# A change to a kernel

A Trainium2 kernel in raw Bass for eight cores. Each change is traced through the code before it is run; then its result is given, and at the end why.

## The inputs

From the reference program:

~~~python
kernel_name = 'mk_dlrm_tower_d1_rec_r8_507c0c'
~~~

The reference program's inputs, by name, type and shape, before any split over the cores:

~~~text
r_dense_x: float32 [2048, 128]
ids: int32 [2048, 26]
tbl_0: float32 [1000, 128]
tbl_1: float32 [1250, 128]
tbl_2: float32 [125000, 128]
tbl_3: float32 [1250, 128]
tbl_4: float32 [1000, 128]
tbl_5: float32 [1250, 128]
tbl_6: float32 [12500, 128]
tbl_7: float32 [1250, 128]
tbl_8: float32 [12500, 128]
tbl_9: float32 [12500, 128]
tbl_10: float32 [12500, 128]
tbl_11: float32 [12500, 128]
tbl_12: float32 [1000, 128]
tbl_13: float32 [1250, 128]
tbl_14: float32 [12500, 128]
tbl_15: float32 [1250, 128]
tbl_16: float32 [1250, 128]
tbl_17: float32 [1000, 128]
tbl_18: float32 [1000, 128]
tbl_19: float32 [12500, 128]
tbl_20: float32 [12500, 128]
tbl_21: float32 [1000, 128]
tbl_22: float32 [1250, 128]
tbl_23: float32 [1250, 128]
tbl_24: float32 [1250, 128]
tbl_25: float32 [1000, 128]
W_top1: float32 [479, 512]
b_top1: float32 [512]
W_top2: float32 [512, 256]
b_top2: float32 [256]
W_top3: float32 [256, 1]
~~~

## The kernel

This version passes the check below.

~~~python
from contextlib import ExitStack
import concourse.bass as bass
from concourse import mybir
F32 = mybir.dt.float32
F32R = mybir.dt.float32r
F16 = mybir.dt.float16
I32 = mybir.dt.int32
ALU = mybir.AluOpType
ACT = mybir.ActivationFunctionType
P = 128
NCORES = 8
NTILE = 2
BLK = NTILE * P
H1, H2 = 512, 256
NH1, NH2 = H1 // P, H2 // P
ROWS = (1000, 1250, 125000, 1250, 1000, 1250, 12500, 1250, 12500, 12500, 12500, 12500, 1000,
        1250, 12500, 1250, 1250, 1000, 1000, 12500, 12500, 1000, 1250, 1250, 1250, 1000)
NF = len(ROWS)
NHOT = 10
HOT = sorted(range(NF), key=lambda f: (ROWS[f], f))[:NHOT]
COLD = [f for f in range(NF) if f not in HOT]
NCOLD = len(COLD)
ORDER = [NF] + COLD + HOT
PITCH = 32
NCH = [-(-ROWS[f] // P) for f in HOT]
CH0 = [sum(NCH[:t]) for t in range(NHOT + 1)]
LOADS = [[0], [1], [2, 3, 4], [5, 6, 7], [8, 9]]
LOAD_OF = {t: n for n, ts in enumerate(LOADS) for t in ts}
PAIR = 2
NPAIR_HOT = NHOT // PAIR
assert NHOT % PAIR == 0
NSPLIT = 3
SPLIT_CH = max(NCH)
NPLACE = 2
PER_BANK = 4
NGROUP = NCOLD // PER_BANK
assert NCOLD % PER_BANK == 0
QUAD = 32
NQ = P // QUAD
SLOT = 64
PER_ZBANK = 512 // SLOT
NZBANK = QUAD // PER_ZBANK
NPART = 2
PART = QUAD // NPART
DOTS = NF
assert 2 * DOTS <= SLOT
NDIRECT = 4
FIRST_DIRECT = NF + 1 - NQ * NDIRECT
NREST = FIRST_DIRECT - 1
assert NREST * NREST <= P
REST, DENSE = NDIRECT, NDIRECT + 1
NSTEP = NDIRECT + 2
NPAIR = NF * (NF + 1) // 2
def direct_feature(j, k):
    return FIRST_DIRECT + NDIRECT * j + k
EARLY = [("O", 0), ("O", 1), ("T", 0, 0), ("O", 2), ("T", 0, 1), ("O", 3), ("T", 0, 2), ("O", 4), ("O", 5),
         ("T", 0, 3), ("O", 6), ("T", 1, 0), ("O", 7), ("T", 1, 1), ("O", 8), ("O", 9)]
LATE = [("T", 1, 2), ("T", 1, 3)]
FILLS = EARLY + LATE
NEARLY = len(EARLY)
FILL_OF = [FILLS.index(("O", t)) for t in range(NHOT)]
ONES_ROW, SIGN_ROW = NHOT, 32
SPREAD_ROWS = SIGN_ROW + NHOT
assert ONES_ROW < SIGN_ROW
def members(g):
    return range(PER_BANK * g, PER_BANK * (g + 1))
def pair_tables(j):
    return range(PAIR * j, PAIR * (j + 1))
def hot_runs(j):
    runs, at = [], 0
    for c in range(max(NCH[t] for t in pair_tables(j))):
        ts = [t for t in pair_tables(j) if c < NCH[t]]
        runs.append((c, ts, at))
        at += len(ts)
    return runs
def cols(s):
    return slice(P * s, P * (s + 1))
def laid_out(**widths):
    at, parts = 0, {}
    for name, width in widths.items():
        parts[name] = slice(at, at + width)
        at += width
    return parts, at
EARLY_PARTS, EARLY_WIDTH = laid_out(ident=P, dense_t=BLK)
WEIGHT_PARTS, WEIGHT_WIDTH = laid_out(w1=NSTEP * H1 - H1, w2=NH1 * H2, w3=NH2, b1=NH1, b2=NH2, w1_dense=H1)
SPREAD_PARTS, SPREAD_WIDTH = laid_out(ids=BLK + 2, weights=NHOT * P // 2)
def last_fill(s):
    return max(n for n, f in enumerate(FILLS) if f[0] == "O" or f[1] == s) + 1
def build(nc, d, cold_tables, out):
    with ExitStack() as ctx:
        def sb(name, shape, dt=F32):
            return ctx.enter_context(nc.sbuf_tensor(name, shape, dt))
        def psum(name):
            return ctx.enter_context(nc.psum_tensor(name, [P, 512], F32))
        def sem(name):
            return ctx.enter_context(nc.semaphore(name))
        ids_lim = sb("ids_lim", [P, NTILE + 2, NCOLD], I32)
        ids_neg = sb("ids_neg", [P, NTILE, NCOLD], I32)
        ids_ok = sb("ids_ok", [P, NTILE, NCOLD], I32)
        hot_load = sb("hot_load_sb", [SPREAD_ROWS, SPREAD_WIDTH], I32)
        hot_lim = hot_load[0:NHOT, SPREAD_PARTS["ids"]]
        spread = hot_load[:, SPREAD_PARTS["weights"]].bitcast(F16).rearrange("r (t p) -> r t p", p=P)
        hot_ids = sb("hot_ids", [SPREAD_ROWS, BLK], F16)
        behind = sb("behind", [P, NHOT, BLK], F16)
        emb = [sb(f"emb{s}", [P, NCOLD, P]) for s in range(NTILE)]
        embT = sb("embT", [P, BLK, PITCH])
        raw = sb("raw", [P, CH0[NHOT], P])
        tab_hi = [sb(f"tab_hi{k}", [P, SPLIT_CH, P], F32R) for k in range(NSPLIT)]
        tab_lo = [sb(f"tab_lo{k}", [P, SPLIT_CH, P], F32R) for k in range(NSPLIT)]
        hot = [sb(f"hot{k}", [P, BLK * max(sum(NCH[t] for t in pair_tables(j)) for j in range(k, NPAIR_HOT, NPLACE))],
                  F32R) for k in range(NPLACE)]
        rest = [emb[s][0:NREST, 0:NREST, :] for s in range(NTILE)]
        early_sb = sb("early_sb", [P, EARLY_WIDTH])
        ident_sb, dense_t = (early_sb[:, EARLY_PARTS[name]] for name in ("ident", "dense_t"))
        z = sb("z", [P, DENSE, BLK])
        weights_sb = sb("weights_sb", [P, WEIGHT_WIDTH])
        w1_sb, w2_sb, w3_sb, b1_sb, b2_sb, w1_dense = (weights_sb[:, WEIGHT_PARTS[name]] for name in
                                                       ("w1", "w2", "w3", "b1", "b2", "w1_dense"))
        w1_sb = w1_sb.rearrange("p (k h) -> p k h", h=H1)
        w2_sb = w2_sb.rearrange("p (m h) -> p m h", h=H2)
        h1 = sb("h1", [P, NH1, BLK])
        h2 = sb("h2", [P, NH2, BLK])
        y = sb("y", [1, BLK])
        tp = [psum(f"tp{k}") for k in range(2)]
        hp = [psum(f"hp{k}") for k in range(2)]
        dots = ctx.enter_context(nc.psum_tensor("dots", [P, QUAD, SLOT], F32))
        zp = [dots[:, PER_ZBANK * k:PER_ZBANK * (k + 1), :].rearrange("p i g -> p (i g)") for k in range(NZBANK)]
        spread_bank = zp + [hp[1]]
        assert NPAIR_HOT <= len(spread_bank)
        def fill_bank(n):
            return (tp + hp)[n % 4] if n < NEARLY else tp[n % 2]
        def layer_bank(s, m):
            return ((hp + tp)[m] if s == 0 else zp[m])[:, 0:P]
        def second_bank(s, n):
            return (hp, tp)[s][n][:, 0:P]
        def out_bank(s):
            return (hp, tp)[s][0][0:1, 0:P]
        def dot_slots(i0, n):
            return dots[:, i0:i0 + n, 0:2 * DOTS].rearrange("p i (e g) -> p i e g", g=DOTS)
        ids_in = sem("ids_in")
        hot_in = sem("hot_in")
        early_in = sem("early_in")
        weights_in = sem("weights_in")
        tables_in = [sem(f"tables_in{n}") for n in range(len(LOADS))]
        dense_put = sem("dense_put")
        pad_zero = sem("pad_zero")
        hot_cleared = sem("hot_cleared")
        clamped = sem("clamped")
        hot_clamped = sem("hot_clamped")
        ids_spread = sem("ids_spread")
        behind_ready = sem("behind_ready")
        table_hi = sem("table_hi")
        table_lo = sem("table_lo")
        hot_made = sem("hot_made")
        gathered = [[sem(f"gathered{s}_{g}") for g in range(NGROUP)] for s in range(NTILE)]
        filled = sem("filled")
        emptied = sem("emptied")
        interacted = [sem(f"interacted{s}") for s in range(NTILE)]
        dots_by_vector = [sem(f"dots_by_vector{s}") for s in range(NTILE)]
        dots_by_scalar = [sem(f"dots_by_scalar{s}") for s in range(NTILE)]
        rest_by_vector = [sem(f"rest_by_vector{s}") for s in range(NTILE)]
        rest_by_scalar = [sem(f"rest_by_scalar{s}") for s in range(NTILE)]
        rest_in = [sem(f"rest_in{s}") for s in range(NTILE)]
        h1_full = [sem(f"h1_full{s}") for s in range(NTILE)]
        h1_ready = [sem(f"h1_ready{s}") for s in range(NTILE)]
        h2_full = [sem(f"h2_full{s}") for s in range(NTILE)]
        h2_ready = [sem(f"h2_ready{s}") for s in range(NTILE)]
        y_full = [sem(f"y_full{s}") for s in range(NTILE)]
        y_ready = sem("y_ready")
        stored = sem("stored")
        def hot_chunk(t, c):
            j = t // PAIR
            at = next(at + ts.index(t) for chunk, ts, at in hot_runs(j) if chunk == c)
            return hot[j % NPLACE][:, BLK * at:BLK * (at + 1)]
        def raw_of(t):
            return raw[:, CH0[t]:CH0[t + 1], :]
        block = ctx.enter_context(nc.Block())
        @block.sync
        def _(sp):
            def load_tables(n):
                chunks = slice(CH0[LOADS[n][0]], CH0[LOADS[n][-1] + 1])
                sp.dma_start(raw[:, chunks, :], d["hot_tables"][:, chunks, :]).then_inc(tables_in[n], 16)
            sp.dma_start(ids_lim[:], d["ids_cold"]).then_inc(ids_in, 16)
            load_tables(0)
            load_tables(1)
            sp.dma_start(early_sb[:], d["early"]).then_inc(early_in, 16)
            for n in range(2, len(LOADS)):
                load_tables(n)
            sp.dma_start(weights_sb[:], d["weights"]).then_inc(weights_in, 16)
            for s in range(NTILE):
                sp.wait_ge(rest_by_vector[s], NPART)
                sp.wait_ge(rest_by_scalar[s], NPART)
                sp.dma_start(z[0:NREST * NREST, REST, cols(s)], rest[s]).then_inc(rest_in[s], 16)
            sp.wait_ge(y_ready, NTILE)
            sp.dma_start(out, y[:]).then_inc(stored, 16)
            sp.wait_ge(stored, 16)
        @block.gpsimd
        def _(pool):
            nc.gpsimd.memset(embT[:, :, NF + 1:PITCH], 0.0).then_inc(pad_zero, 1)
            pool.wait_ge(clamped, 3)
            for s in range(NTILE):
                for n in range(NCOLD):
                    nc.gpsimd.indirect_dma_start(
                        emb[s][:, n, :], None, cold_tables[n],
                        bass.IndirectOffsetOnAxis(ids_ok[:, s, n:n + 1], 0),
                    ).then_inc(gathered[s][n // PER_BANK], 16)
        def place(copy, s, part, quadrants, rest_done, direct_done):
            for c in quadrants:
                row = QUAD * c + PART * part
                last = copy(rest[s][:, :, row:row + PART],
                            dot_slots(PART * part, PART)[QUAD * c:QUAD * c + NREST, :, c % 2, 0:NREST
                                                         ].rearrange("a i b -> a b i"))
            last.then_inc(rest_done, 1)
            for c in quadrants:
                row = P * s + QUAD * c + PART * part
                for j in range(NQ):
                    b = direct_feature(j, 0) - 1
                    last = copy(z[QUAD * j:QUAD * (j + 1), 0:NDIRECT, row:row + PART],
                                dot_slots(PART * part, PART)[QUAD * c:QUAD * (c + 1), :, c % 2, b:b + NDIRECT
                                                             ].rearrange("a i b -> a b i"))
            last.then_inc(direct_done, 1)
        @block.scalar
        def _(act):
            act.dma_start(hot_load[:], d["hot_load"]).then_inc(hot_in, 16)
            def keep_behind(j):
                act.wait_ge(ids_spread, j + 1)
                nc.scalar.copy(behind[:, PAIR * j:PAIR * (j + 1), :],
                               spread_bank[j][:].rearrange("p (t b) -> p t b", b=BLK)).then_inc(behind_ready, 1)
            def make_high(t):
                act.wait_ge(tables_in[LOAD_OF[t]], 16)
                if t >= NSPLIT:
                    act.wait_ge(filled, FILL_OF[t - NSPLIT] + 1)
                nc.scalar.copy(tab_hi[t % NSPLIT][:, 0:NCH[t], :], raw_of(t)).then_inc(table_hi, 1)
            def empty(n):
                act.wait_ge(filled, n + 1)
                bank = fill_bank(n)
                if FILLS[n][0] == "O":
                    nc.scalar.copy(embT[:, :, 1 + NCOLD + FILLS[n][1]], bank[:, 0:BLK]).then_inc(emptied, 1)
                else:
                    _, s, g = FILLS[n]
                    m = members(g)
                    nc.scalar.copy(embT[:, cols(s), 1 + m[0]:2 + m[-1]].rearrange("d b f -> d f b"),
                                   bank[:, 0:P * len(m)].rearrange("d (f b) -> d f b", b=P)).then_inc(emptied, 1)
            def place_dots(s, part):
                act.wait_ge(interacted[s], part + 1)
                place(nc.scalar.copy, s, part, (2, 3), rest_by_scalar[s], dots_by_scalar[s])
            def relu_first(s, m):
                act.wait_ge(h1_full[s], m + 1)
                nc.scalar.activation(h1[:, m, cols(s)], layer_bank(s, m), ACT.Relu, bias=b1_sb[:, m:m + 1]
                                     ).then_inc(h1_ready[s], 1)
            def relu_second(s):
                for n in range(NH2):
                    act.wait_ge(h2_full[s], n + 1)
                    nc.scalar.activation(h2[:, n, cols(s)], second_bank(s, n), ACT.Relu, bias=b2_sb[:, n:n + 1]
                                         ).then_inc(h2_ready[s], 1)
            def output(s):
                act.wait_ge(y_full[s], 1)
                nc.scalar.copy(y[:, cols(s)], out_bank(s)).then_inc(y_ready, 1)
            for j in range(NPAIR_HOT):
                keep_behind(j)
            rounded = 0
            for n in range(NEARLY):
                while rounded < min(NHOT, NSPLIT) and FILL_OF[rounded] - 1 <= n:
                    make_high(rounded)
                    rounded += 1
                empty(n)
                if rounded >= NSPLIT and rounded < NHOT and n >= FILL_OF[rounded - NSPLIT]:
                    make_high(rounded)
                    rounded += 1
            for part in range(NPART):
                place_dots(0, part)
            for n in range(NEARLY, len(FILLS)):
                empty(n)
            for part in range(NPART):
                place_dots(1, part)
            act.wait_ge(weights_in, 16)
            for m in range(NH1):
                relu_first(0, m)
            for m in range(NH1):
                relu_first(1, m)
                if m == 1:
                    relu_second(0)
            output(0)
            relu_second(1)
            output(1)
        @block.vector
        def _(dve):
            nc.vector.memset(hot_ids[:], 1.0).then_inc(hot_cleared, 1)
            dve.wait_ge(ids_in, 16)
            ids_raw = ids_lim[:, 0:NTILE, :]
            rows, top = (ids_lim[:, NTILE + k:NTILE + k + 1, :].broadcast_to([P, NTILE, NCOLD]) for k in range(2))
            nc.vector.scalar_tensor_tensor(out=ids_neg[:], in0=ids_raw, scalar=0, in1=rows,
                                           op0=ALU.is_lt, op1=ALU.mult).then_inc(clamped, 1)
            dve.wait_ge(clamped, 1)
            nc.vector.tensor_tensor(ids_neg[:], ids_raw, ids_neg[:], ALU.add).then_inc(clamped, 1)
            dve.wait_ge(clamped, 2)
            nc.vector.scalar_tensor_tensor(out=ids_ok[:], in0=ids_neg[:], scalar=0, in1=top,
                                           op0=ALU.max, op1=ALU.min).then_inc(clamped, 1)
            dve.wait_ge(hot_in, 16)
            dve.wait_ge(hot_cleared, 1)
            hot_raw, hot_least, hot_top = hot_lim[:, 0:BLK], hot_lim[:, BLK:BLK + 1], hot_lim[:, BLK + 1:BLK + 2]
            nc.vector.tensor_scalar(hot_ids[0:NHOT, :], hot_raw, hot_least, hot_top, ALU.max, ALU.min)
            nc.vector.tensor_scalar(hot_ids[SIGN_ROW:SPREAD_ROWS, :], hot_raw, 0, None, ALU.is_lt
                                    ).then_inc(hot_clamped, 1)
            def make_hot(j):
                dve.wait_ge(behind_ready, j + 1)
                if j >= NPLACE:
                    dve.wait_ge(filled, FILL_OF[PAIR * (j - NPLACE) + PAIR - 1] + 1)
                for c, ts, at in hot_runs(j):
                    last = nc.vector.tensor_scalar(
                        hot[j % NPLACE][:, BLK * at:BLK * (at + len(ts))].rearrange("p (t b) -> p t b", b=BLK),
                        behind[:, ts[0]:ts[-1] + 1, :], float(c), None, ALU.is_equal)
                last.then_inc(hot_made, 1)
            def make_low(t):
                dve.wait_ge(table_hi, t + 1)
                if t >= NSPLIT:
                    dve.wait_ge(filled, FILL_OF[t - NSPLIT] + 1)
                half = NCH[t] // 2
                for c in (slice(0, half), slice(half, NCH[t])):
                    last = nc.vector.tensor_tensor(tab_lo[t % NSPLIT][:, c, :], raw_of(t)[:, c, :],
                                                   tab_hi[t % NSPLIT][:, c, :].bitcast(F32), ALU.subtract)
                last.then_inc(table_lo, 1)
            for j in range(NPAIR_HOT):
                make_hot(j)
                if j == 1:
                    dve.wait_ge(early_in, 16)
                    for s in range(NTILE):
                        nc.vector.tensor_copy(embT[:, cols(s), 0].rearrange("d (h i e) -> d h e i", h=2, e=2),
                                              dense_t[:, cols(s)].rearrange("d (h e i) -> d h e i", h=2, e=2)
                                              ).then_inc(dense_put, 1)
                for t in pair_tables(j):
                    make_low(t)
            for s in range(NTILE):
                for part in range(NPART):
                    dve.wait_ge(interacted[s], part + 1)
                    place(nc.vector.tensor_copy, s, part, (0, 1), rest_by_vector[s], dots_by_vector[s])
        @block.tensor
        def _(pe):
            pe.wait_ge(hot_in, 16)
            pe.wait_ge(hot_clamped, 1)
            for t in range(NHOT):
                j, k = divmod(t, PAIR)
                last = nc.tensor.matmul(spread_bank[j][:, BLK * k:BLK * (k + 1)], spread[:, t, :], hot_ids[:],
                                        start=True, stop=True)
                if k == PAIR - 1:
                    last.then_inc(ids_spread, 1)
            def fill(n):
                bank = fill_bank(n)
                if FILLS[n][0] == "O":
                    t = FILLS[n][1]
                    pe.wait_ge(hot_made, t // PAIR + 1)
                    pe.wait_ge(table_lo, t + 1)
                else:
                    _, s, g = FILLS[n]
                    pe.wait_ge(gathered[s][g], 16 * PER_BANK)
                before = [e for e in range(n) if fill_bank(e) is bank]
                if before:
                    pe.wait_ge(emptied, before[-1] + 1)
                if FILLS[n][0] == "O":
                    for c in range(NCH[t]):
                        nc.tensor.matmul(bank[:, 0:BLK], tab_hi[t % NSPLIT][:, c, :], hot_chunk(t, c),
                                         start=(c == 0), stop=False)
                        last = nc.tensor.matmul(bank[:, 0:BLK], tab_lo[t % NSPLIT][:, c, :], hot_chunk(t, c),
                                                start=False, stop=(c == NCH[t] - 1))
                else:
                    for k, m in enumerate(members(g)):
                        last = nc.tensor.transpose(bank[:, P * k:P * (k + 1)], emb[s][:, m, :], ident_sb)
                last.then_inc(filled, 1)
            def interact(s, part):
                if part == 0:
                    pe.wait_ge(emptied, last_fill(s))
                    pe.wait_ge(dense_put, s + 1)
                if s > 0:
                    pe.wait_ge(dots_by_vector[s - 1], part + 1)
                    pe.wait_ge(dots_by_scalar[s - 1], part + 1)
                for i in range(PART * part, PART * (part + 1)):
                    for h in range(2):
                        b = P * s + 2 * QUAD * h + 2 * i
                        last = nc.tensor.matmul(
                            dot_slots(i, 1)[2 * QUAD * h:2 * QUAD * (h + 1), 0, :, :],
                            embT[:, b:b + 2, :].rearrange("d e f -> d (e f)"), embT[:, b:b + 2, 1:NF + 1],
                            start=True, stop=True)
                last.then_inc(interacted[s], 1)
            def first_layer(s, m):
                columns = slice(P * m, P * (m + 1))
                nc.tensor.matmul(layer_bank(s, m), w1_dense[:, columns], dense_t[:, cols(s)], start=True, stop=False)
                for k in range(NDIRECT):
                    nc.tensor.matmul(layer_bank(s, m), w1_sb[:, k, columns], z[:, k, cols(s)],
                                     start=False, stop=False)
                pe.wait_ge(rest_in[s], 16)
                nc.tensor.matmul(layer_bank(s, m), w1_sb[0:NREST * NREST, REST, columns],
                                 z[0:NREST * NREST, REST, cols(s)], start=False, stop=True).then_inc(h1_full[s], 1)
            def second_layer(s):
                for n in range(NH2):
                    for m in range(NH1):
                        pe.wait_ge(h1_ready[s], m + 1)
                        last = nc.tensor.matmul(second_bank(s, n), w2_sb[:, m, P * n:P * (n + 1)], h1[:, m, cols(s)],
                                                start=(m == 0), stop=(m == NH1 - 1))
                    last.then_inc(h2_full[s], 1)
            def output(s):
                pe.wait_ge(h2_ready[s], NH2)
                for n in range(NH2):
                    last = nc.tensor.matmul(out_bank(s), w3_sb[:, n:n + 1], h2[:, n, cols(s)],
                                            start=(n == 0), stop=(n == NH2 - 1))
                last.then_inc(y_full[s], 1)
            pe.wait_ge(early_in, 16)
            for n in range(NEARLY):
                if n == 3:
                    pe.wait_ge(behind_ready, NPAIR_HOT)
                fill(n)
            pe.wait_ge(pad_zero, 1)
            for part in range(NPART):
                interact(0, part)
            for n in range(NEARLY, len(FILLS)):
                fill(n)
            for part in range(NPART):
                interact(1, part)
            pe.wait_ge(weights_in, 16)
            for m in range(NH1):
                first_layer(0, m)
            pe.wait_ge(dots_by_vector[1], NPART)
            pe.wait_ge(dots_by_scalar[1], NPART)
            first_layer(1, 0)
            first_layer(1, 1)
            second_layer(0)
            first_layer(1, 2)
            output(0)
            first_layer(1, 3)
            second_layer(1)
            output(1)
def pair_row(f, g):
    return f * (2 * NF + 1 - f) // 2 + g - f - 1
def kernel(**inputs):
    import numpy as np
    import concourse.bacc as bacc
    from concourse.bass_utils import run_bass_kernel_spmd
    ids = np.asarray(inputs["ids"])
    dense = np.asarray(inputs["r_dense_x"])
    batch = ids.shape[0]
    assert batch == NCORES * BLK
    w1 = np.asarray(inputs["W_top1"])
    w1_laid = np.zeros((DENSE, P, H1), w1.dtype)
    for j in range(NQ):
        for k in range(NDIRECT):
            b = direct_feature(j, k)
            for a in range(b):
                w1_laid[k, QUAD * j + a] = w1[pair_row(*sorted((ORDER[a], ORDER[b])))]
    for b in range(1, NREST + 1):
        for a in range(b):
            w1_laid[REST, NREST * a + b - 1] = w1[pair_row(*sorted((ORDER[a], ORDER[b])))]
    spread = np.zeros((SPREAD_ROWS, NHOT, P), np.float16)
    for t in range(NHOT):
        spread[t, t] = 1
        spread[ONES_ROW, t] = -NCH[t] * np.arange(P)
        spread[SIGN_ROW + t, t] = ROWS[HOT[t]]
    limit = np.broadcast_to(np.array([[ROWS[f] for f in COLD], [ROWS[f] - 1 for f in COLD]], np.int32), (P, 2, NCOLD))
    hot_limit = np.array([[-ROWS[f], ROWS[f] - 1] for f in HOT], np.int32)
    def whole(parts, width, **arrays):
        laid = np.zeros((P, width), np.float32)
        for name, part in parts.items():
            if name in arrays:
                laid[:, part] = arrays[name]
        return laid
    hot_tables = np.zeros((P, CH0[NHOT], P), np.float32)
    for t, f in enumerate(HOT):
        padded = np.zeros((P * NCH[t], P), np.float32)
        padded[:ROWS[f]] = inputs[f"tbl_{f}"]
        hot_tables[:, CH0[t]:CH0[t + 1]] = padded.reshape(P, NCH[t], P)
    same = {
        "hot_tables": hot_tables,
        "weights": whole(
            WEIGHT_PARTS, WEIGHT_WIDTH,
            w1=w1_laid.transpose(1, 0, 2).reshape(P, -1), w1_dense=w1[NPAIR:],
            w2=np.asarray(inputs["W_top2"]).reshape(NH1, P, H2).transpose(1, 0, 2).reshape(P, -1),
            w3=np.asarray(inputs["W_top3"]).reshape(NH2, P).T,
            b1=np.asarray(inputs["b_top1"]).reshape(NH1, P).T, b2=np.asarray(inputs["b_top2"]).reshape(NH2, P).T),
    }
    for f in COLD:
        same[f"tbl_{f}"] = np.ascontiguousarray(inputs[f"tbl_{f}"])
    in_maps = []
    for core in range(NCORES):
        mine = slice(BLK * core, BLK * (core + 1))
        cold = ids[mine][:, COLD].reshape(NTILE, P, NCOLD).transpose(1, 0, 2)
        hot_load = np.zeros((SPREAD_ROWS, SPREAD_WIDTH), np.int32)
        hot_load[0:NHOT, SPREAD_PARTS["ids"]] = np.concatenate([ids[mine][:, HOT].T, hot_limit], axis=1)
        hot_load[:, SPREAD_PARTS["weights"]] = spread.reshape(SPREAD_ROWS, -1).view(np.int32)
        dense_t = dense[mine].reshape(NTILE, 2, QUAD, 2, P).transpose(4, 0, 1, 3, 2).reshape(P, BLK)
        in_maps.append({
            "ids_cold": np.ascontiguousarray(np.concatenate([cold, limit], axis=1)),
            "hot_load": hot_load,
            "early": whole(EARLY_PARTS, EARLY_WIDTH, ident=np.eye(P), dense_t=dense_t),
            **same,
        })
    nc = bacc.Bacc("TRN2", target_bir_lowering=False, num_devices=NCORES)
    d = {name: nc.dram_tensor(name, a.shape, mybir.dt.from_np(a.dtype), kind="ExternalInput").ap()
         for name, a in in_maps[0].items()}
    out = nc.dram_tensor("out", (1, BLK), F32, kind="ExternalOutput").ap()
    build(nc, d, [d[f"tbl_{f}"] for f in COLD], out)
    r = run_bass_kernel_spmd(nc, in_maps, core_ids=list(range(NCORES)))
    outs = [r.results[core]["out"].reshape(NTILE, 2, 2, QUAD).transpose(0, 1, 3, 2) for core in range(NCORES)]
    return np.concatenate([o.reshape(BLK, 1) for o in outs], axis=0)
~~~

## The check

Each version is built for the chip and then run in the instruction-level simulator with its race detector on. The run must end, and the outputs must be finite and agree with the reference within bounds. A version can fail by a data race, a semaphore race, a deadlock, NaN or inf, wrong values, a read of memory that it has not written, or a refusal by the build. The simulator fills memory that was never written with NaN and refuses most reads of bytes that still belong to an earlier tile. The race detector takes semaphore waits and drains, with what follows from them, as order. Queue order serves between TensorE's matmuls and transposes, except in the row-tile case below; on another engine it does not order a compute instruction's write after an earlier compute instruction's read, whatever the distance. It also counts as data races, when nothing orders them, two engines on one PSUM bank and 32-partition quadrant, reads included; two matmuls from different row tiles of one tiling mode into one bank and quadrant; and two Pool instructions in which different Q7 cores both read or both write the same 16 partitions, the cores being counted from each operand's start partition. A wait on an engine's compute instruction covers its earlier compute instructions. Most reads of SBUF or PSUM bytes last written under another tensor's name are refused, padding included.

## Change 1, to the kernel above

~~~diff
--- before.py
+++ after.py
@@ -30,6 +30,8 @@
 NPAIR_HOT = NHOT // PAIR
 assert NHOT % PAIR == 0
 NSPLIT = 3
+LOW_BY_POOL = {5: 8, 9: 16}
+LOW_BY_VECTOR = [t for t in range(NHOT) if t not in LOW_BY_POOL]
 SPLIT_CH = max(NCH)
 NPLACE = 2
 PER_BANK = 4
@@ -53,6 +55,8 @@
 NPAIR = NF * (NF + 1) // 2
 def direct_feature(j, k):
     return FIRST_DIRECT + NDIRECT * j + k
+PADS_OF_TILE = 4
+PAD_BEHIND = [{1: 0, 3: 1, 5: 2, 7: 3}, {26: 0, 27: 1, 28: 2, 29: 3}]
 EARLY = [("O", 0), ("O", 1), ("T", 0, 0), ("O", 2), ("T", 0, 1), ("O", 3), ("T", 0, 2), ("O", 4), ("O", 5),
          ("T", 0, 3), ("O", 6), ("T", 1, 0), ("O", 7), ("T", 1, 1), ("O", 8), ("O", 9)]
 LATE = [("T", 1, 2), ("T", 1, 3)]
@@ -130,7 +134,7 @@
         def fill_bank(n):
             return (tp + hp)[n % 4] if n < NEARLY else tp[n % 2]
         def layer_bank(s, m):
-            return ((hp + tp)[m] if s == 0 else zp[m])[:, 0:P]
+            return (hp[m % 2] if s == 0 else zp[m])[:, 0:P]
         def second_bank(s, n):
             return (hp, tp)[s][n][:, 0:P]
         def out_bank(s):
@@ -151,6 +155,7 @@
         behind_ready = sem("behind_ready")
         table_hi = sem("table_hi")
         table_lo = sem("table_lo")
+        low_by_pool = {t: sem(f"low_by_pool{t}") for t in LOW_BY_POOL}
         hot_made = sem("hot_made")
         gathered = [[sem(f"gathered{s}_{g}") for g in range(NGROUP)] for s in range(NTILE)]
         filled = sem("filled")
@@ -196,7 +201,20 @@
             sp.wait_ge(stored, 16)
         @block.gpsimd
         def _(pool):
-            nc.gpsimd.memset(embT[:, :, NF + 1:PITCH], 0.0).then_inc(pad_zero, 1)
+            def behind_gather(i):
+                for s in range(NTILE):
+                    if i in PAD_BEHIND[s]:
+                        size = P // PADS_OF_TILE
+                        b = P * s + size * PAD_BEHIND[s][i]
+                        nc.gpsimd.memset(embT[:, b:b + size, NF + 1:PITCH], 0.0).then_inc(pad_zero, 1)
+                for t, first in LOW_BY_POOL.items():
+                    c = i - first
+                    if 0 <= c < NCH[t]:
+                        if c == 0:
+                            pool.wait_ge(table_hi, t + 1)
+                        nc.gpsimd.tensor_tensor(
+                            tab_lo[t % NSPLIT][:, c, :], raw_of(t)[:, c, :],
+                            tab_hi[t % NSPLIT][:, c, :].bitcast(F32), ALU.subtract).then_inc(low_by_pool[t], 1)
             pool.wait_ge(clamped, 3)
             for s in range(NTILE):
                 for n in range(NCOLD):
@@ -204,6 +222,7 @@
                         emb[s][:, n, :], None, cold_tables[n],
                         bass.IndirectOffsetOnAxis(ids_ok[:, s, n:n + 1], 0),
                     ).then_inc(gathered[s][n // PER_BANK], 16)
+                    behind_gather(s * NCOLD + n)
         def place(copy, s, part, quadrants, rest_done, direct_done):
             for c in quadrants:
                 row = QUAD * c + PART * part
@@ -269,18 +288,20 @@
                     rounded += 1
             for part in range(NPART):
                 place_dots(0, part)
-            for n in range(NEARLY, len(FILLS)):
-                empty(n)
+            empty(NEARLY)
+            act.wait_ge(weights_in, 16)
+            relu_first(0, 0)
+            relu_first(0, 1)
+            empty(NEARLY + 1)
+            relu_first(0, 2)
+            relu_first(0, 3)
             for part in range(NPART):
                 place_dots(1, part)
-            act.wait_ge(weights_in, 16)
-            for m in range(NH1):
-                relu_first(0, m)
-            for m in range(NH1):
+            relu_second(0)
+            relu_first(1, 0)
+            output(0)
+            for m in range(1, NH1):
                 relu_first(1, m)
-                if m == 1:
-                    relu_second(0)
-            output(0)
             relu_second(1)
             output(1)
         @block.vector
@@ -329,7 +350,8 @@
                                               dense_t[:, cols(s)].rearrange("d (h e i) -> d h e i", h=2, e=2)
                                               ).then_inc(dense_put, 1)
                 for t in pair_tables(j):
-                    make_low(t)
+                    if t not in LOW_BY_POOL:
+                        make_low(t)
             for s in range(NTILE):
                 for part in range(NPART):
                     dve.wait_ge(interacted[s], part + 1)
@@ -349,7 +371,10 @@
                 if FILLS[n][0] == "O":
                     t = FILLS[n][1]
                     pe.wait_ge(hot_made, t // PAIR + 1)
-                    pe.wait_ge(table_lo, t + 1)
+                    if t in LOW_BY_POOL:
+                        pe.wait_ge(low_by_pool[t], NCH[t])
+                    else:
+                        pe.wait_ge(table_lo, LOW_BY_VECTOR.index(t) + 1)
                 else:
                     _, s, g = FILLS[n]
                     pe.wait_ge(gathered[s][g], 16 * PER_BANK)
@@ -370,6 +395,7 @@
                 if part == 0:
                     pe.wait_ge(emptied, last_fill(s))
                     pe.wait_ge(dense_put, s + 1)
+                    pe.wait_ge(pad_zero, PADS_OF_TILE * (s + 1))
                 if s > 0:
                     pe.wait_ge(dots_by_vector[s - 1], part + 1)
                     pe.wait_ge(dots_by_scalar[s - 1], part + 1)
@@ -383,6 +409,8 @@
                 last.then_inc(interacted[s], 1)
             def first_layer(s, m):
                 columns = slice(P * m, P * (m + 1))
+                if s == 0 and m >= 2:
+                    pe.wait_ge(h1_ready[0], m - 1)
                 nc.tensor.matmul(layer_bank(s, m), w1_dense[:, columns], dense_t[:, cols(s)], start=True, stop=False)
                 for k in range(NDIRECT):
                     nc.tensor.matmul(layer_bank(s, m), w1_sb[:, k, columns], z[:, k, cols(s)],
@@ -408,24 +436,26 @@
                 if n == 3:
                     pe.wait_ge(behind_ready, NPAIR_HOT)
                 fill(n)
-            pe.wait_ge(pad_zero, 1)
             for part in range(NPART):
                 interact(0, part)
-            for n in range(NEARLY, len(FILLS)):
-                fill(n)
+            fill(NEARLY)
+            pe.wait_ge(weights_in, 16)
+            pe.wait_ge(dots_by_vector[0], NPART)
+            pe.wait_ge(dots_by_scalar[0], NPART)
+            first_layer(0, 0)
+            first_layer(0, 1)
+            fill(NEARLY + 1)
+            first_layer(0, 2)
+            first_layer(0, 3)
             for part in range(NPART):
                 interact(1, part)
-            pe.wait_ge(weights_in, 16)
-            for m in range(NH1):
-                first_layer(0, m)
+            second_layer(0)
             pe.wait_ge(dots_by_vector[1], NPART)
             pe.wait_ge(dots_by_scalar[1], NPART)
             first_layer(1, 0)
-            first_layer(1, 1)
-            second_layer(0)
-            first_layer(1, 2)
             output(0)
-            first_layer(1, 3)
+            for m in range(1, NH1):
+                first_layer(1, m)
             second_layer(1)
             output(1)
 def pair_row(f, g):
~~~

### Trace

**Step 1. Inventory, in the diff's order.**
- `LOW_BY_POOL = {5: 8, 9: 16}` and `LOW_BY_VECTOR`: tables 5 and 9 get their low parts elsewhere.
- `PADS_OF_TILE`, `PAD_BEHIND`: the embT pad memset becomes eight pieces.
- `layer_bank`: tile 0 uses `hp[m % 2]` instead of hp0, hp1, tp0, tp1.
- New semaphores `low_by_pool{t}`.
- gpsimd: `behind_gather(i)` issues memsets and subtracts between gathers.
- scalar: tail reordered, with empties, first-layer relus and place_dots interleaved.
- vector: `make_low` skipped for tables 5 and 9.
- tensor: low-part waits, pad waits, a `h1_ready` wait in `first_layer`, and a reordered tail.

**Step 2. Sizes.** ROWS holds seven tables of 1000 rows, so `HOT` is seven of 1000 and three of 1250. NCH is 8 for t=0..6 and 10 for t=7..9. NCOLD is 16, so i runs 0..31. Table 5 chunks go at i=8..15, table 9 chunks at i=16..25. All `NCH[t]` chunks are issued, and `pe.wait_ge(low_by_pool[t], NCH[t])` can be met with 8 and 10.

**Step 3. Are the Pool subtracts ordered on the slots?** Table 5 uses slot 2, last used by table 2. Pool waits `table_hi >= 6`. That increment comes from `make_high(5)`, which waited `filled >= FILL_OF[2] + 1` = 4, and fill 3 itself waited for the low part of table 2. The raw rows are covered too, as `make_high` waits on `tables_in`. Afterwards `make_high(8)` and `make_low(8)` wait `filled >= 9`, and fill 8 waited for all eight Pool increments. Table 9 uses slot 0 behind table 6, by `filled >= 11` in `make_high(9)`. Ordered in both directions.

**Step 4. Operands and counts.** The subtract reads and writes SBUF only, on all partitions from 0, so no PSUM reaches Pool and the Q7 cores keep their own partitions. The output stays F32R as in `make_low`. No Pool subtract reads another's output. `LOW_BY_VECTOR` is [0,1,2,3,4,6,7,8]; table 8 waits `table_lo >= 8`, and the Vector makes eight increments. The counts agree.

**Step 5. Can Pool's wait starve the gathers?** FILL_OF is [0,1,3,5,7,8,10,12,14,15]. At i=8 Pool blocks for `table_hi >= 6`. On scalar, `make_high(3)` follows empty(2), `make_high(4)` follows empty(3), `make_high(5)` follows empty(4). Fill 4 is T(0,1), needing gathers 4..7, already issued. At i=16 Pool waits `table_hi >= 10`; `make_high(9)` follows empty(10), whose predecessors need gathers up to 15 and table 5's chunks up to i=15. Both precede the block. The last Pool wait is met, so no cycle arises here.

**Step 6. Pads.** Tile 0 pieces start at 0, 32, 64, 96 (i=1,3,5,7), tile 1 at 128..224 (i=26..29). `interact(s, ...)` reads `embT[:, b:b+2, :]` with b inside tile s only. It waits `pad_zero >= 4` or 8, all from Pool. Every pad byte is written before its read, and tile 1 memsets touch bytes disjoint from what interact(0) reads.

**Step 7. The reordered tails as a possible deadlock.** PE: interact(0), fill 16, first_layer(0,0), (0,1), fill 17, (0,2), (0,3), interact(1), second_layer(0), first_layer(1,0), output(0), and the rest. Scalar: place_dots(0), empty 16, relu(0,0), relu(0,1), empty 17, relu(0,2), relu(0,3), place_dots(1), relu_second(0), relu(1,0), output(0), and the rest. first_layer(0,0) waits `rest_in[0]`, fed by place_dots(0), the Vector and SP; nothing later is needed. The two orders match producer to consumer throughout.

**Step 8. Banks of tile 0's first layer.** hp0 and hp1 were last filled by fills 14 and 15; `emptied >= 16` in interact(0) covers their reads. first_layer(0,0) writes hp0 and (0,1) writes hp1. For m=2, `pe.wait_ge(h1_ready[0], m - 1)` is 1, so relu(0,0) has read hp0; for m=3 it is 2, covering hp1. Reuse inside the layer is guarded. Fills 16 and 17 use tp0 and tp1, untouched by tile 0's layer now.

**Step 9. Who next writes hp0 after first_layer(0,2)?** `second_bank(0, n)` is `hp[n]`, so second_layer(0) with n=0, m=0 issues a `start=True` matmul into hp0. Its only wait is `pe.wait_ge(h1_ready[s], m + 1)`, that is 1. The pending reader of hp0 is relu_first(0,2), whose completion is `h1_ready[0]` = 3. A value of 1 was already required before first_layer(0,2), and 2 before (0,3), so the wait adds nothing. In the earlier layout hp0 held m=0 only, so a value of 1 was exactly enough.

**Step 10. Does any wait in between supply the order?** After first_layer(0,3) PE runs interact(1,0) and interact(1,1). Their waits are `emptied >= 18`, `dense_put >= 2`, `pad_zero >= 8`, and `dots_by_vector[0]`, `dots_by_scalar[0]` at 1 and 2. `emptied` 18 comes from empty 17, which stands before relu_first(0,2) on scalar; `dots_by_scalar[0]` comes still earlier. The Vector and Pool increments here depend on no relu. The waits on `dots_by_scalar[1]`, which would cover relu(0,2), come after second_layer(0). So scalar's read of hp0 and PE's write to hp0 stay unordered. The 64 interact matmuls give time but no order. The Trainium skill's PSUM page says two engines on one bank and quadrant must be guarded by a semaphore, reads included.

**Step 11. hp1 and the rest.** For n=1 the writes follow the m=3 wait of n=0, `h1_ready >= 4`, so hp1 is safe. The n=0, m=1 matmul (wait 2) has the same lack against relu(0,2). Tile 1's layer in zp waits for both `dots_by_*[1]`; second_bank(1) in tp follows emptied 18; output(0) in hp0 follows `h2_ready[0] >= 2`. z columns of tiles 0 and 1 are disjoint.

**Step 12. Weighing.** One fault stands: the first matmul of second_layer(0) overwrites hp0 with `h1_ready[0] >= 1` while relu_first(0,2), increment 3, may still read it. The missing order holds on every schedule, so a detector that works from waits should report it even if timing spares the values. Wrong values would be only its late consequence. The Pool work, the pads and the deadlock suspicions closed. The forecast is a data race on PSUM bank hp0 between TensorE and ScalarE.

Verdict before the run: it fails with a data race (chance of passing: 4 in 100).

### Result

The version failed with a data race.

~~~text
PsumBankConflict: PSUM bank conflict (core 0): PE WRITE(hp0) and the earlier Activation READ(hp0) both use PSUM bank 2, partitions 0-31, and nothing orders them: the earlier instruction is Activation instruction #57 and engine PE is only synchronized with Activation instructions through #56.
Prior Instruction I-300 : ACT Activation wait:S[h1_full0]>=3 out=[dt.float32@h1_set+512:[[1024, 128], [1, 128]]] in=[dt.float32@hp0_set:[[512, 128], [1, 128]], dt.float32@weights_sb_set+3588:[[4104, 128], [1, 1]], 1, 0] func=ActivationFunctionType.Relu  update:S[h1_ready0]++1
Current Instruction I-920 :  PE Matmult wait:S[h1_ready0]>=1 out=[dt.float32@hp0_set:[[512, 128], [1, 128]]] in=[dt.float32@h1_set:[[1024, 128], [1, 128]], dt.float32@weights_sb_set+2560:[[4104, 128], [1, 128]]] start_tensor_calc=True stop_tensor_calc=False tile_size=(128, 128) tile_position=(0, 0) 
~~~

## Trying a fix

Steps 9 and 10 found this fault. The prior instruction I-300 is `relu_first(0, 2)`, with wait `h1_full0`>=3; I-920 is the first matmul of `second_layer(0)`, with wait `h1_ready0`>=1. Before writing `hp0` it needs a count of 3, `NH1 - 1`.

~~~diff
--- before.py
+++ after.py
@@ -450,4 +450,5 @@
             for part in range(NPART):
                 interact(1, part)
+            pe.wait_ge(h1_ready[0], NH1 - 1)
             second_layer(0)
             pe.wait_ge(dots_by_vector[1], NPART)
~~~

A count of 3 includes `relu_first(0, 2)`, so every write to `hp0` in `second_layer(0)` follows its read. The existing m=3 wait gives 4 before the first write to `hp1`. No deadlock comes with it: the three relus stand before `place_dots(1, part)` on scalar, and their matmuls are already issued. What remains is a second fault in the later tail, but its banks close by `dots_by_*[1]`, `emptied` and `h2_ready`. Chance of passing: 95 in 100.

The patched version passed the check.

The pass confirms that the added wait for `NH1 - 1` orders the `hp0` read before `second_layer(0)`, and that the simulator finds no second fault in this tail; the patched version was not run on a chip. It cures the fault. The first `hp0` matmul needs the count of 3, so no permissible overlap and no part of the change is given up. The same wait placed inside `second_layer(0)`, before its first matmul, would also do.

## Why change 1 failed

The deciding rule, in the Trainium skill's PSUM page, is that two engines on one bank and quadrant need a semaphore between them, reads included. Before the change the wait for the first `h1` slice did two jobs: it made the input ready and freed the bank. Sharing the bank split the two. On a chip an overlap would be a collision, with an error and mostly wrong reads. The 64 matmuls between make it unlikely, but nothing excludes it (not run).

The trace in hindsight. The forecast was right, and by the real cause. Step 9 decided it, by asking who next writes `hp0` after `first_layer(0, 2)`; step 10 showed that no wait in between covers the relu.

The recount agrees on `FILL_OF`, the chunk counts 8 and 10, slots 2 and 0, `emptied` 16 and 18, the eight Vector increments and the 64 interact matmuls.

The same lack in step 11, at n=0, m=1, is part of this fault and is closed by the same wait in the patched version. That version keeps the Pool subtracts, pad memsets, shared `hp` banks and reordered tails, so its pass settles those doubts for the simulator only. No step rested on left-out lines.

To carry over. When a change makes one PSUM bank serve several outputs in turn, find the next writer of that bank after the last output and check that its own wait, or one before it on the same engine, covers the last reader and not only the first.
